# A change to a kernel

A Trainium2 kernel in raw Bass. Each change is traced through the code before it is run; then its result is given, and at the end why.

## The inputs

The reference program's inputs, by name, type and shape:

~~~text
x: float32 [8, 256, 256]
ctx_2048: float32 [8, 77, 512]
mask_BxS2_ik0: int32 [8, 77]
g_xattn: float32 [2]
g_ffn: float32 [2]
L0_xattn_b: float32 [1]
L0_ffn_gate_w: float32 [64, 256]
L0_ffn_gate_bias: float32 [64]
L0_ffn_Wg: float32 [64, 176, 256]
L0_ffn_Wu: float32 [64, 176, 256]
L0_ffn_Wd: float32 [64, 256, 176]
L0_ffn_Sg: float32 [352, 256]
L0_ffn_Su: float32 [352, 256]
L0_ffn_Sd: float32 [256, 352]
L1_xattn_w_qkv: float32 [768, 256]
L1_xattn_w_proj: float32 [256, 256]
L1_xattn_b_proj: float32 [256]
L1_ffn_norm_w: float32 [256]
L1_ffn_w1: float32 [1024, 256]
L1_ffn_w3: float32 [1024, 256]
L1_ffn_w2: float32 [256, 1024]
L1_ffn_gate_w: float32 [8, 256]
L1_ffn_a1: float32 [8, 16, 256]
L1_ffn_b1: float32 [8, 1024, 16]
L1_ffn_a3: float32 [8, 16, 256]
L1_ffn_b3: float32 [8, 1024, 16]
L1_ffn_a2: float32 [8, 16, 1024]
L1_ffn_b2: float32 [8, 256, 16]
~~~

## The kernel

This version passes the check below. Parts that the changes do not touch are left out, as marked.

~~~python
from contextlib import ExitStack
import concourse.bass as bass
from concourse import mybir
F32 = mybir.dt.float32
F32R = mybir.dt.float32r
BF16 = mybir.dt.bfloat16
FP16 = mybir.dt.float16
I32 = mybir.dt.int32
ALU = mybir.AluOpType
ACT = mybir.ActivationFunctionType
AX = mybir.AxisListType.X
P = 128
BATCH, SEQ, D = 8, 256, 256
T = BATCH * SEQ
NT = T // P
TB = SEQ // P
DC = D // P
# ... lines 18 to 26 left out
HPV = 4
GROUPS = H1 // HPV
# ... lines 29 to 32 left out
NG1 = H1 // HG1
# ... lines 34 to 60 left out
AHEAD = 3
# ... lines 62 to 65 left out
class Chain:
    def __init__(self, eng, sem):
        self.eng, self.sem, self.base, self.k = eng, sem, 0, 0
    def at(self, base):
# ... lines 70 to 78 left out
def after(eng, sem, count):
    if not (isinstance(count, int) and count <= 0):
        eng.wait_ge(sem, count)
def bass_flamingo(nc, A, out):
    with ExitStack() as ctx:
# ... lines 84 to 102 left out
        ident = sb("ident", [P, P])
        triE = sb("triE", [P, E1, E1])
        gates = sb("gates", [P, 4])
        tg = sb("tg", [P, 4])
        nS = sb("nS", [P, 2, D])
# ... lines 108 to 166 left out
        with ExitStack() as region:
# ... lines 168 to 177 left out
            wproj = s("wproj", [P, NG1, D])
# ... lines 179 to 182 left out
            rec = s("rec", [P, TB, HPV])
            recX = s("recX", [P, TB, HPV, P // HPV])
# ... lines 185 to 188 left out
            attN = s("attN", [P, NG1, SEQ])
# ... lines 190 to 268 left out
        ps = ctx.enter_context(nc.psum_tensor("ps", [P, 8, 512], F32))
# ... lines 270 to 272 left out
        dve_own, dve_sub, dve_norms, dve_turn, pool_own, pool_turn = (sem(n) for n in ("dve_own", "dve_sub", "dve_norms", "dve_turn", "pool_own", "pool_turn"))
# ... lines 274 to 306 left out
        d_s, d_mx, d_hl, d_nm, d_nd, d_pt, d_exp, d_pv, d_au, d_den, d_rx, d_att, d_pr, d_x = (
            sem(n) for n in ("d_s", "d_mx", "d_hl", "d_nm", "d_nd", "d_pt", "d_exp", "d_pv", "d_au", "d_den", "d_rx", "d_att", "d_pr", "d_x"))
        e_in, e_st, e_sel = (sem(n) for n in ("e_in", "e_st", "e_sel"))
# ... lines 310 to 322 left out
        def col(ap, t):
            return ap[:, bass.ds(t, 1)]
# ... lines 325 to 347 left out
        def table(eng, row, first, n, low, high):
            _, values = nc.values_load_multi_w_load_instructions(
                row[0:1, bass.ds(first, n)], engines=[eng.engine], min_val=low, max_val=high,
                skip_runtime_bounds_check_because="the tables are clamped to these bounds when they are made")
            return values
        EARLY_B, LATE_B = slice(0, NT - 4), slice(NT - 4, NT)
        EARLY_E, LATE_E = slice(0, NT - 2 * TB), slice(NT - 2 * TB, NT)
        def inside(j):
            return not isinstance(j, int) or 0 <= j < NRUN
        def stores_of(q):
# ... lines 358 to 366 stand in the diff
            n = len(FIRST_BANKS) if isinstance(b, int) and b == 0 else 1
            return FIRST_BANKS[j % n], j - n
        def unit_needs(j):
            return -1 if j < U_K else ROWS_OF[j][0] + U_K if j in ROWS_OF else 0
# ... lines 371 to 379 stand in the diff
        def group(b, gi):
            return GROUPS * b + gi
        def first_of(n):
            return 2 * n - 1
        def second_of(n):
            return 2 * n
# ... lines 386 to 389 left out
        def den_bank(b, gi):
            return HEAD_BANK if last_batch(b) and gi > 1 else (TB * HPV * gi + DEN_AT + AHEAD) % SCORE_BANKS
        def att_read(b, gi):
            return ATT_STEPS * (NG1 * b + gi // 2) + 1 + gi % 2
        def away_done(b, gi):
            return ATT_STEPS * (NG1 * b + gi // 2) + (ATT_STEPS if gi % 2 else 1)
# ... lines 396 to 414 stand in the diff
            b, k = (b - 1, k + STEPS) if k < 0 else (b + 1, k - STEPS) if k >= STEPS else (b, k)
            return None if isinstance(b, int) and not 0 <= b < BATCH else (b, k)
        def group_at(b, k, steps):
            n = at_step(b, k - steps)
            return (n[0], n[1] // (TB * HPV)) if n and n[1] % (TB * HPV) == 0 else None
        def units_at(b, k, later=0):
            for j, steps in enumerate(UNIT_AT):
                if steps[-1] < STEPS and k - later in steps and to_come(b + 1):
                    yield b + 1, j, steps.index(k - later), len(steps)
                if steps[-1] >= STEPS and k - later + STEPS in steps and not (isinstance(b, int) and (b == 0 or k >= STEPS)):
                    yield b, j, steps.index(k - later + STEPS), len(steps)
        def to_come(b):
            return not isinstance(b, int) or b < BATCH
        def last_batch(b):
            return isinstance(b, int) and b + 1 == BATCH
# ... lines 430 to 449 left out
        def _(sp):
# ... lines 451 to 484 left out
            for q in range(WSLOT - 1):
                sp.wait_ge(w_ld[q], 32)
                sp.sem_inc(w_ready, 1)
            sp.wait_ge(b_er, 1)
            with sp.Fori(1, E0 // WSLOT) as i:
                for q in range(WSLOT):
# ... lines 491 to 495 left out
                    sp.sem_inc(w_ready, 1)
            sp.wait_ge(w_ld[WSLOT - 1], 32 * E0 // WSLOT)
            sp.sem_inc(w_ready, 1)
# ... lines 499 to 501 left out
            for kind in range(2):
                for q in range(HPV):
                    rows, h = (2 * q + kind) * DH1, HPV * kind + q
                    sp.dma_start(wproj[rows:rows + DH1], A["wproj"][h * DH1:(h + 1) * DH1]).then_inc(ld_d, 16)
# ... lines 506 to 524 left out
            def load_values(b):
                if b >= 2:
                    sp.wait_ge(d_pv, H1 * (b - 1))
                for g in range(NG1):
                    for kind in range(2):
                        sp.dma_start(v1[0:NKEY, b % 2, 0, g, kind, :, kind, :], A["ctx"][b][:, D:2 * D].rearrange("k (g e q d) -> g e k q d", g=NG1, e=2, q=HPV)[g, kind]).then_inc(d_cv[b % 2], 16)
            def store_nT(b):
                sp.wait_ge(e_in, e_copied(b, TB - 1))
# ... lines 533 to 583 left out
        def _(pool):
# ... lines 585 to 638 left out
            def gather(b):
                need = pool.value_load(exp_row[0:1, b:b + 1], min_val=1, max_val=E0)
                pool.wait_ge(w_ready, need)
                pool.sem_inc(pool_turn, 1)
# ... lines 643 to 645 left out
                pool.indirect_dma_start(out=xg[:, b % XS, :], out_offset=None, in_=n1_rows,
                                        in_offset=bass.IndirectOffsetOnAxis(ap=idx[:, b:b + 1], axis=0)).then_inc(c_g[b % XS], 16)
# ... lines 648 to 665 left out
            def gather_row(b, s, r, k):
                u = TOPK * (TB * b + r) + k
                q = TB * s + r
                pool.indirect_dma_start(out=yg[:, q, k, :], out_offset=None, in_=y_rows,
                                        in_offset=bass.IndirectOffsetOnAxis(ap=slotG[:, u:u + 1], axis=0)).then_inc(k_half if (b, r) == (0, 1) and k < HALF_ROWS else k_ld[q], 16)
# ... lines 671 to 676 left out
            def gather_in_turn(b, n, step):
# ... lines 678 to 680 left out
                pool.wait_ge(d_mx, step + AHEAD)
                pool.sem_inc(pool_turn, 1)
# ... lines 683 to 687 left out
            own.at(own.k)
# ... lines 689 to 694 left out
            def split(k):
# ... lines 696 to 706 left out
                def part(ap, j):
                    return ap[:, j:j + 1, :] if 6 <= k < 10 else ap[:, j * RAW // 2:(j + 1) * RAW // 2]
                own.step(pool.tensor_tensor(part(low, 0), part(raw, 0), part(high, 0).bitcast(F32), ALU.subtract))
                pool.tensor_tensor(part(low, 1), part(raw, 1), part(high, 1).bitcast(F32), ALU.subtract).then_inc(r_done, 1)
            def e_power(b):
                pool.wait_ge(e_in, E_STEPS * b + E_VE)
                tiles = slice(TB * b, TB * (b + 1))
                pool.tensor_tensor(r0[:, tiles], ve[:, tiles], half[:, tiles], ALU.pow).then_inc(e_in, 1)
            def context(b, r):
                pool.wait_ge(d_ctx, 16 * b + 16)
                if not (isinstance(b, int) and b < 2):
                    pool.wait_ge(d_pt, EXPS * (b - 1))
                    pool.sem_inc(pool_turn, 1)
                rows = kM[0:DKEY, r, :, 0:NKEY]
                pool.tensor_copy(rows, kraw[0:DKEY]).then_inc(d_ck, 1)
                pool.wait_ge(d_ck, CK * b + 1)
                pool.tensor_tensor(ktmp[0:DKEY], rows.bitcast(F32), klow[0:DKEY].unsqueeze(2).broadcast_to([DKEY, HP1, NKEY]), ALU.mult).then_inc(d_ck, 1)
                pool.wait_ge(d_ck, CK * b + 2)
                pool.tensor_tensor(rows, kraw[0:DKEY], ktmp[0:DKEY], ALU.subtract).then_inc(d_ck, 1)
            def add_bias(b):
                pool.wait_ge(d_n, TB * b + TB)
# ... lines 728 to 738 stand in the diff
            def sum_rows(b, r):
                t, q = TB * b + r, TB * (b % 2) + r
                pool.wait_ge(k_ld[q], landed(b, r))
                pool.wait_ge(k_red, 2 * t)
                own.step(pool.tensor_tensor(yg[:, q, 0:2, :], yg[:, q, 0:2, :], yg[:, q, 4:6, :], ALU.add))
                own.link(pool.tensor_tensor(yg[:, q, 2:4, :], yg[:, q, 2:4, :], yg[:, q, 6:8, :], ALU.add))
# ... lines 745 to 747 left out
            def long_work(b, quarter):
# ... lines 749 to 753 left out
                if last_batch(b) and quarter == 1:
                    f_rest_nT(0)
                if last_batch(b) and quarter == 2:
                    f_masks(0)
                if last_batch(b) and quarter == 3:
                    f_rest_lT(0)
            def pool_batch(b, s, i):
# ... lines 761 to 771 left out
                for n in range(TB * TOPK):
                    at = GATHER_STEP * n
                    if to_come(b + 3):
                        gather_in_turn(b + 3, n, STEPS * b + at)
                    if at in SUM_AFTER and b and to_come(b + 2):
                        sum_rows(b + 2, SUM_AFTER.index(at))
                    if at == (FIRST_VE_AT if b == 0 else VE_AT) and to_come(b + 2):
                        power_d(b + 7, slice(s, s + 1))
                    if at == E_POW_AT and b:
# ... lines 781 to 788 stand in the diff
                    own.link(pool.memset(triE[:], 1.0))
                    pool.affine_select(out=triE[:], in_=triE[:], compare_op=ALU.is_gt, fill=0.0, base=0,
                                       pattern=[[1, E1], [-1, E1]], channel_multiplier=0).then_inc(const_ready, 1)
            def f_masks(b):
                pool.wait_ge(e_sel, SEL_DONE + SEL_STEPS * (TB * b >= EARLY_E.stop))
                after(pool, f_low, LOW_STEPS * b)
                tiles = slice(TB * b, TB * (b + 1))
                for kind in range(3):
                    pool.tensor_copy(maskS[:, kind, :, :].rearrange("p t (e r) -> p t e r", e=E1),
                                     selE[:, kind, tiles, :].unsqueeze(3).broadcast_to([P, TB, E1, R1]))
                pool.tensor_copy(maskS[:, 3, :, :], rho[:, tiles].unsqueeze(2).broadcast_to([P, TB, ER])).then_inc(f_low, 1)
# ... lines 800 to 814 left out
            pool.wait_ge(d_zero, ZERO_PIECES)
            context(0, 0)
            for n in range(NORM_GATHERS, TB * TOPK):
                gather_row(1, 1, *divmod(n, TOPK))
            pool.wait_ge(d_gate, 1)
            add_bias(0)
# ... lines 821 to 828 stand in the diff
                f_masks(b)
                f_rest_lT(b)
        @block.scalar
        def _(act):
            act.wait_ge(ld_small, 64)
            act.activation(tg[:], gates[:], ACT.Tanh).then_inc(tanh_ready, 1)
            def a_copy_nT(t, r):
                act.wait_ge(a_t, t + 1)
                after(act, a_s, t - 1)
                act.copy(nT[:, r, :, :], ps[:, 0, 0:D].rearrange("p (c n) -> p c n", c=DC)).then_inc(a_nT, 1)
# ... lines 839 to 842 left out
            def a_copy_pT(t):
                act.wait_ge(a_pt, t + 1)
                after(act, a_o, t)
                for c in range(DC):
                    act.copy(pTA[:, c * HC0:(c + 1) * HC0, :],
# ... lines 848 to 860 left out
            def b_copy_nT(t):
                r = t % 2
                act.wait_ge(b_t, t + 1)
                act.copy(turned(t), ps[:, 3 * r, 0:D].rearrange("p (c n) -> p c n", c=DC)).then_inc(b_nT, 1)
# ... lines 865 to 870 left out
            def s_y_out(t, r, i):
                act.wait_ge(c_dn, t + 1)
                after(act, s_add, t - 1)
                act.activation(yC[:, r, :], ps[:, 6, 0:D], ACT.Copy, scale=tg[:, 2:3]).then_inc(s_y, 1)
            def s_copy_hT(t):
                act.wait_ge(s_th, t + 1)
                after(act, c_dn, t)
                act.copy(hT[:], ps[0:IC, 4, :].rearrange("p (f c n) -> p f c n", f=2, c=2)).then_inc(s_hT, 1)
# ... lines 879 to 882 left out
            def s_step(t, r, i, tiles=()):
                first = isinstance(t, int) and t == 0
                for f in range(2):
# ... lines 886 to 888 left out
                    act.copy(us[:, f, :], ps[:, 2 + f, I0:GU]).then_inc(s_u, 1)
# ... lines 890 to 911 left out
            def c_copy_xT(b, n):
# ... lines 913 to 916 left out
                act.copy(xT[:, n % 2, :, :], ps[:, n % 2, 0:D].rearrange("p (c n) -> p c n", c=DC)).then_inc(c_xT, 1)
            def store_y(b, n):
                act.wait_ge(c_y, b + 1)
                act.dma_start(y_rows[bass.ds(b * P, P), :], yC[:, n % YS, :]).then_inc(c_st[n % YS], 16)
# ... lines 921 to 943 left out
            def l_copy_hT(n):
# ... lines 945 to 948 left out
                act.copy(hT[:], ps[0:IC, 5, :].rearrange("p (f c n) -> p f c n", f=2, c=2)).then_inc(l_hT, 1)
# ... lines 950 to 961 left out
            def d_unit(b, r, j):
# ... lines 963 to 965 left out
                if j < U_K:
                    i = act.copy(nTD[:], two)
                elif j == U_K:
                    i = act.copy(kqh[:, 0, :, :], two)
                elif j == U_V:
                    for kind in range(2):
                        i = act.copy(v1[:, r, 1:3, :, kind, :, kind, :].rearrange("p t g q d -> p (t g) q d"),
                                     ps[:, bank, :].rearrange("p (t e q d) -> p t e q d", t=TB * NG1, e=2, q=HPV)[:, :, kind, :, :])
                elif j == U_Q:
                    i = act.activation(kqh[:, 1, :, :], two, ACT.Copy, scale=float(DH1) ** -0.5)
                else:
                    m, p = ROWS_OF[j]
                    if m:
                        for h in range(2):
                            rows = slice(h * (P // 2), (P // 2, DKEY)[h])
                            i = act.copy(qP[rows, p:p + 2, h, :], ps[rows, bank, :].rearrange("p (c n) -> p c n", c=DC))
                    else:
                        i = act.copy(kM[0:DKEY, r, p:p + 2, NKEY:NK1], ps[0:DKEY, bank, :].rearrange("p (c n) -> p c n", c=DC))
                i.then_inc(d_ea, 1)
            def d_land(b, gi):
                act.wait_ge(d_nm, first_of(group(b, gi) + 1))
                after(act, d_nd, 16 * XROWS * group(b, gi))
                act.copy(nmT[:], ps[0:XROWS * HPV, 4, SEQ:2 * SEQ]).then_inc(d_nm, 1)
            def d_move(b, gi):
                act.wait_ge(d_nm, second_of(group(b, gi) + 1))
                for m in range(XROWS):
                    act.dma_start(qP[DKEY + m:DKEY + m + 1, 2 * gi:2 * gi + 2, :, :].rearrange("p a e n -> p (a e) n").bitcast(F32), nmT[m * HPV:(m + 1) * HPV, :]).then_inc(d_nd, 16)
            def d_exps(b, gi, i):
# ... lines 994 to 999 stand in the diff
                act.copy(attU[:], ps[:, 4, 0:SEQ]).then_inc(d_au, 1)
            def f_high_nT(b, r, i):
                act.wait_ge(f_ld[r], 16 * (i + 1))
                after(act, f_h, FC1 * (b - 1))
                act.copy(nTE[0][:, r, :, :], nA[:, r, :, :]).then_inc(f_nT, 1)
            def f_copy_masks(b, r):
                act.wait_ge(f_low, LOW_STEPS * b + LOW_TURNED)
                after(act, f_out, OUT_STEPS * (b - 1))
                act.copy(maskT[:, r, 0:2, :], ps[:, 6, :].rearrange("p (k n) -> p k n", k=2))
                act.copy(maskT[:, r, 2:4, :], ps[:, 7, :].rearrange("p (k n) -> p k n", k=2)).then_inc(f_low, 1)
            def f_high_lT(b, r):
                act.wait_ge(f_low, LOW_STEPS * b + LOW_CHOSEN)
                after(act, f_d, FC1 * (b - 1))
                act.copy(lT[0][:, r, :, :, :], lF).then_inc(f_low, 1)
            def f_copy_half():
                act.wait_ge(f_half, 1)
                act.wait_ge(d_ck, CK * BATCH)
                act.copy(maskT[:, 0, 0:2, :], ps[:, HEAD_BANK, :].rearrange("p (k n) -> p k n", k=2)).then_inc(f_half, 1)
            def f_copy_rest():
                act.wait_ge(f_low, LOW_TURNED)
                act.copy(maskT[:, 0, 2:4, :], ps[:, HEAD_BANK, :].rearrange("p (k n) -> p k n", k=2)).then_inc(f_low, 1)
# ... lines 1021 to 1023 left out
            def f_head(k):
                if k == SELECT_AT[0]:
                    e_exp(EARLY_E, 0)
                if k == HEAD_HIGH_AT:
# ... lines 1028 to 1030 left out
                if k == HEAD_HALF_AT + 1:
                    f_copy_half()
                if k == HEAD_TURN_AT + 1:
                    f_copy_rest()
                if k == HEAD_COPY_AT:
                    act.wait_ge(d_pt, EXPS * (BATCH - 1))
                    f_high_lT(0, 0)
            def d_step(b, r, k):
                if n := group_at(b, k, MOVE_AT):
                    d_move(*n)
                if n := group_at(b, k, LAND_AT):
                    d_land(*n)
                for i, at in enumerate(BANK_AT):
                    if n := group_at(b, k, at):
# ... lines 1045 to 1050 stand in the diff
                    if part == parts - 1:
                        d_unit(u, r if u is b else 1 - r, j)
            def d_batch(b, r, i):
                for k in range(STEPS):
                    d_step(b, r, k)
            for j in range(UNITS):
                d_unit(0, 0, j)
            batches(act, d_batch)
            for k in range(STEPS, STEPS + TAIL):
# ... lines 1060 to 1065 left out
            def f_high_g(b, f):
# ... lines 1067 to 1070 left out
                act.copy(gT[0][:, f % 2, :, :], gg[:, f % 2, :, :]).then_inc(f_gh, 1)
                act.wait_ge(f_gs, n + 1)
                act.copy(gsT[0][:, f % 2, :], gsum[:, f % 2, :]).then_inc(f_gsh, 1)
            def f_batch(b, r, i):
                for f in range(FC1):
                    if f == LATE_EXP_AT and isinstance(b, int) and b == 0:
                        e_exp(LATE_E, 1)
                    if f == PREP_AT + 1 and not last_batch(b):
                        f_copy_masks(b + 1, 1 - r)
                    f_silu(b, f, False)
                    if f == LOW_AT + 1 and not last_batch(b):
# ... lines 1082 to 1085 left out
                    if f == OUT_AT and not last_batch(b):
# ... lines 1087 to 1091 left out
        def _(pe):
            def mm(o, lhsT, rhs, start, stop, **kw):
                return pe.matmul(o, lhsT, rhs, start=start, stop=stop, **kw)
            def transpose_n(bank, r):
                for c in range(DC):
                    last = pe.transpose(ps[:, bank, c * P:(c + 1) * P], nS[:, r, c * P:(c + 1) * P], ident[:])
                return last
            pe.wait_ge(const_ready, 2)
            two_idents = ident[:].unsqueeze(1).broadcast_to([P, 2, P])
            def keep_busy(bank, n):
                for _ in range(n):
                    mm(ps[:, bank, 0:2 * P], ident[:], two_idents, True, True)
# ... lines 1104 to 1341 left out
            def d_unit(b, j, parts=(0, 1)):
                bank, last_unit = unit_bank(b, j)
                after(pe, d_ea, UNITS * b + last_unit + 1)
                if last_unit in RESTS:
                    pe.wait_ge(d_el, len(RESTS) * b + RESTS.index(last_unit) + 1)
                if unit_needs(j) > last_unit:
                    pe.wait_ge(d_ea, UNITS * b + unit_needs(j) + 1)
                if j < U_K:
                    pe.wait_ge(d_n, TB * b + TB)
                    for r in range(TB):
                        for c in range(DC):
                            last = pe.transpose(ps[:, bank, (c * TB + r) * P:(c * TB + r + 1) * P], nS[:, r, c * P:(c + 1) * P], ident[:])
                elif j in (U_K, U_Q):
                    at = D if j == U_K else 0
                    for g in parts:
                        for c in range(DC):
                            last = mm(ps[:, bank, g * SEQ:(g + 1) * SEQ], wqkv[:, c, at + g * P:at + (g + 1) * P], nTD[:, c, :], c == 0, c == DC - 1)
                elif j == U_V:
                    for r in parts:
                        for c in range(DC):
                            last = mm(ps[:, bank, r * D:(r + 1) * D], nTD[:, c, r * P:(r + 1) * P], wqkv[:, c, 2 * D:3 * D], c == 0, c == DC - 1)
                else:
                    m, p0 = ROWS_OF[j]
# ... lines 1365 to 1367 left out
                    for e in range(2):
                        p = p0 + e
                        o = ps[:, bank, e * SEQ:(e + 1) * SEQ]
                        mm(o, place[:, 2 - 2 * m, p % NPAR, :], kqh[:, m, p // NPAR, :], True, False)
                        last = mm(o, place[:, 3 - 2 * m, p % NPAR, :], kql[:, m, p // NPAR, :], False, True)
                if 1 in parts:
                    last.then_inc(d_p, 1)
            def d_scores(b, k, s):
                h, t = k // TB, k % TB
                if k % (TB * HPV) == 0:
# ... lines 1378 to 1380 left out
                after(pe, d_mx, STEPS * b + k - SCORE_BANKS + 1)
                mm(ps[:, k % SCORE_BANKS, 0:NKP], qP[0:DKEY, h // 2, h % 2, t * P:(t + 1) * P], kM[0:DKEY, s, h // 2, :], True, True).then_inc(d_s, 1)
            KEYS_AT = (0, NKEY, NKEY + P)
            def d_turn_max(b, gi):
                pe.wait_ge(d_hl, 2 * group(b, gi) + 2)
                after(pe, d_nm, second_of(group(b, gi)))
                after(pe, d_au, group(b, gi) - 1)
                for t in range(TB):
                    last = pe.transpose(ps[0:XROWS * HPV, 4, SEQ + t * P:SEQ + (t + 1) * P], hl[:, gi % 2, t, :, :].rearrange("p x q -> p (x q)").bitcast(F32), ident[:])
                last.then_inc(d_nm, 1)
            def d_across(b, gi, i, s):
                if i == 0:
                    pe.wait_ge(d_nd, 16 * XROWS * (group(b, gi) + 1))
                after(pe, d_exp, EXPS * b + BANKS * gi + i - 2)
                for half in range(2):
                    h, c = HPV * gi + (2 * i + half) // 3, (2 * i + half) % 3
                    last = mm(ps[:, 5 + i % 3, half * SEQ:(half + 1) * SEQ], kM[:, s, h // 2, KEYS_AT[c]:KEYS_AT[c] + P], qP[:, h // 2, h % 2, :], True, True)
                last.then_inc(d_pt, 1)
            def d_values(b, gi, s, i):
# ... lines 1400 to 1402 left out
                after(pe, d_au, group(b, gi))
                after(pe, d_nm, second_of(min(group(b, gi) + 2, GROUPS * BATCH) if isinstance(b, int) else group(b, gi) + 2))
                for c, rows in enumerate((NKEY, P, P)):
                    for q in range(HPV):
                        last = mm(ps[32 * q:32 * (q + 1), 4, 0:SEQ], v1[0:rows, s, c, gi // 2, gi % 2, q, :, :].rearrange("p a d -> p (a d)"),
                                  pT[0:rows, pT_slot(gi, q // 2), q % 2, c, :], c == 0, c == 2, skip_group_check=True)
                        if c == 2:
                            last.then_inc(d_pv, 1)
            def d_dens(b, gi):
                pe.wait_ge(d_au, group(b, gi) + 1)
                after(pe, d_den, second_of(group(b, gi)))
# ... lines 1414 to 1420 stand in the diff
                last.then_inc(d_den, 1)
            def d_return(b, gi):
                pe.wait_ge(d_rx, first_of(group(b, gi) + 1))
                after(pe, d_att, att_read(b, gi - 1) if gi else ATT_STEPS * NG1 * b)
                after(pe, d_x, TB * b)
                if gi and not (isinstance(b, int) and b == 0):
                    pe.wait_ge(e_in, E_STEPS * b)
# ... lines 1428 to 1448 stand in the diff
                for r in range(TB):
                    for c in range(DC):
                        last = mm(ps[:, bank, at + r * E1:at + (r + 1) * E1], nTs[:, c, r * P:(r + 1) * P], ga13[:, c, 0:E1], c == 0, c == DC - 1)
                last.then_inc(e_in, 1)
            def head_masks(kind):
                for j in range(2):
                    for t in range(TB):
                        at = j * SEQ + t * P
                        last = pe.transpose(ps[:, HEAD_BANK, at:at + P], maskS[:, kind + j, t, :], ident[:])
                return last
            def f_head(k):
                if k == HEAD_HALF_AT:
# ... lines 1461 to 1464 left out
                if k == HEAD_TURN_AT:
                    pe.wait_ge(f_half, 2)
                    head_masks(2).then_inc(f_low, 1)
                if k == HEAD_RANKS_AT:
                    f_ranks(0, 0, HEAD_BANK)
            def f_ranks(b, r, bank):
                pe.wait_ge(f_low, LOW_STEPS * b + LOW_COPIED)
                for m in range(2):
                    for c in range(DC):
                        last = mm(ps[:, bank, m * SEQ:(m + 1) * SEQ], ga13[:, c, E1 + m * ER:E1 + (m + 1) * ER],
                                  nA[:, r, c, :], c == 0, c == DC - 1)
                last.then_inc(f_low, 1)
            def split_products(o, stationary, moving, start, stop, **kw):
                for n, (a, b) in enumerate(((0, 0), (0, 1), (1, 0))):
                    last = mm(o, stationary[a], moving[b], start and n == 0, stop and n == 2, **kw)
                return last
            def f_base(b, r, f, m):
                for c in range(DC):
                    split_products(ps[:, f % 4, m * SEQ:(m + 1) * SEQ], [w[:, m, c, f * P:(f + 1) * P] for w in w13],
                                   [n[:, r, c, :] for n in nTE], m == 0 and c == 0, False, skip_group_check=True)
            def d_step(b, s, i, k):
                if n := group_at(b, k, DEN_AT):
                    d_dens(*n)
                if n := at_step(b, k + AHEAD):
                    d_scores(*n, s if k + AHEAD < STEPS else 1 - s)
                if n := group_at(b, k, TURN_AT):
                    d_turn_max(*n)
                for bank, at in enumerate(BANK_AT):
                    if n := group_at(b, k, at):
                        d_across(*n, bank, s if n[0] is b else 1 - s)
                if n := group_at(b, k, VALUES_AT):
                    d_values(*n, s if n[0] is b else 1 - s, i if n[0] is b or s else i - 1)
# ... lines 1497 to 1509 stand in the diff
                    f_head(k)
            def d_batch(b, s, i):
                for k in range(STEPS):
                    d_step(b, s, i, k)
            pe.wait_ge(d_zero, ZERO_PIECES)
            for j in range(UNITS):
                d_unit(0, j)
            for k in range(AHEAD):
# ... lines 1518 to 1523 left out
                    f_base(0, 0, f, m)
            pe.wait_ge(r_done, 12)
            pe.wait_ge(f_nT, NT_LOW)
            pe.wait_ge(d_mx, STEPS * BATCH)
            for k in range(STEPS, STEPS + TAIL):
# ... lines 1529 to 1541 stand in the diff
            def late_turn():
                pe.wait_ge(e_in, E_STEPS * (BATCH - 1) + E_NORMED[1])
                for r in range(TB):
                    for c in range(DC):
                        last = pe.transpose(ps[:, 6, r * D + c * P:r * D + (c + 1) * P], nS[:, r, c * P:(c + 1) * P], ident[:])
                    last.then_inc(e_in, 1)
            def f_masks(b):
                if isinstance(b, int) and b == 1:
                    pe.wait_ge(e_in, E_STEPS * BATCH)
                pe.wait_ge(f_low, LOW_STEPS * b + LOW_MASKS)
                for kind in range(4):
                    for t in range(TB):
                        at = (kind % 2) * SEQ + t * P
                        last = pe.transpose(ps[:, 6 + kind // 2, at:at + P], maskS[:, kind, t, :], ident[:])
                last.then_inc(f_low, 1)
            def f_low_rank(r, f, m, which):
                return split_products(ps[:, f % 4, m * SEQ:(m + 1) * SEQ], [w[:, m, f * P:(f + 1) * P] for w in b13],
                                      [n[:, r, which, m, :] for n in lT], False, True, skip_group_check=True)
# ... lines 1560 to 1569 left out
            def f_free(b, f):
                if f == 0:
                    pe.wait_ge(f_nT, NT_STEPS * b + NT_LOW)
                if f == 3 and isinstance(b, int) and b == 0:
                    pe.wait_ge(d_x, NT)
# ... lines 1575 to 1580 left out
            def f_down(b, f):
# ... lines 1582 to 1589 left out
                for t in range(TB):
                    last = split_products(ps[:, 4, t * D:(t + 1) * D], [g[:, f % 2, t * P:(t + 1) * P] for g in gsT],
                                          [w[:, f, ER:ER + D] for w in aw2], f == 0 and t == 0, False, skip_group_check=True)
                last.then_inc(f_dn, 1)
            def f_low_out(b):
                pe.wait_ge(f_out, OUT_STEPS * b + OUT_ADDED)
                for t in range(TB):
                    last = mm(ps[:, 4, t * D:(t + 1) * D], um[:, 0, t * P:(t + 1) * P], b2T[:], False, True, skip_group_check=True)
# ... lines 1598 to 1622 left out
        def _(dve):
# ... lines 1624 to 1697 left out
            def a_step(t, r, i):
# ... lines 1699 to 1712 left out
                dve.tensor_tensor(oA[:], o[:, :, 0:DH0], recA[:].unsqueeze(2).broadcast_to([P, H0, DH0]), ALU.mult).then_inc(a_od, 1)
# ... lines 1714 to 1757 left out
            def choose(tiles):
# ... lines 1759 to 1798 left out
                dve.tensor_tensor(rw_, rw_, ssum_.unsqueeze(2).broadcast_to([P, nt, E0]), ALU.mult).then_inc(b_rw, 1)
# ... lines 1800 to 1871 left out
            def c_step(j, i, n):
                dve.wait_ge(c_g[n % XS], 16 * (turn(i, n, XS) + 1))
                after(dve, c_y, j - XS + 1)
                dve.tensor_scalar(wS[:, n % XS:n % XS + 1], xg[:, n % XS, bass.ds(D - 1 + regs["expert"][n], 1)], 0.0, None, ALU.add).then_inc(c_w, 1)
# ... lines 1876 to 1883 left out
            def clear(n):
# ... lines 1885 to 1896 left out
                elif n == 11:
                    dve.tensor_reduce(rec[:], ident[:].rearrange("p (q e d) -> p e q d", q=HPV, e=2), AX, ALU.add).then_inc(d_zero, 1)
                elif n == 12:
                    dve.wait_ge(d_zero, n)
                    dve.tensor_reduce(halves[:], rec[:], AX, ALU.add).then_inc(d_zero, 1)
# ... lines 1902 to 1908 left out
            def e_ve_in(b):
# ... lines 1910 to 1913 left out
                dve.tensor_scalar(ve[:, tiles], rr[:, tiles], LN_EPS * RMS_EPS, None, ALU.add).then_inc(e_in, 1)
# ... lines 1915 to 1917 left out
            def e_norm(b, r):
                dve.wait_ge(d_p, min(UNITS * (b + 2) + 1, UNITS * BATCH))
                after(dve, e_in, E_STEPS * b)
                norm(TB * b + r, r, rr).then_inc(e_in, 1)
            def e_copy(b, r, bank, at):
                dve.wait_ge(e_in, e_turned(b, r))
                after(dve, e_st, 16 * b)
                dve.wait_ge(ld_e, 16 * 5)
                dve.tensor_tensor(nTs[:, :, r * P:(r + 1) * P], ps[:, bank, at:at + D].rearrange("p (c n) -> p c n", c=DC),
                                  nwP[:].unsqueeze(2).broadcast_to([P, DC, P]), ALU.mult).then_inc(e_in, 1)
            def e_take(b, bank, at):
                dve.wait_ge(e_in, E_STEPS * b + E_LOGITS)
                dve.tensor_copy(lg[:, TB * b:TB * (b + 1), :], ps[:, bank, at:at + TB * E1].rearrange("p (t e) -> p t e", t=TB)).then_inc(e_in, 1)
            def select(tiles, phase, gt, eq, part):
# ... lines 1932 to 1938 left out
                if part == 0:
                    dve.wait_ge(e_in, E_STEPS * (tiles.stop // TB))
# ... lines 1941 to 1980 left out
            def d_reduce(b, s, r, part):
# ... lines 1982 to 1985 left out
                cols = slice(part * D // 2, (part + 1) * D // 2)
                dve.tensor_reduce(ysum[:, q, cols], yg[:, q, :, cols].rearrange("p k d -> p d k"), AX, ALU.add).then_inc(k_red, 1)
            def d_sum(b, s, r):
                t = TB * b + r
                sub.at(sum_step(b) + r)
                dve.wait_ge(k_red, 2 * t + 2)
                dve.scalar_tensor_tensor(out=x[:, bass.ds(t, 1), :], in0=ysum[:, TB * s + r, None, :], scalar=tg[:, 2:3],
                                         in1=x[:, bass.ds(t, 1), :], op0=ALU.mult, op1=ALU.add).then_inc(k_used, 1)
                dve.wait_ge(k_used, t + 1)
                sub.step(dve.bn_stats(stD[:, s, r, :], x[:, bass.ds(t, 1), :].rearrange("p t d -> p (t d)")))
            def d_ve(b, s):
                sub.at(sum_step(b) + TB)
# ... lines 1998 to 2002 left out
            def d_rstd(b, s):
                sub.at(sum_step(b) + 2 * TB)
                newton(pow_ready, b + 5, r0D[:, s, :], r1D[:, s, :], veD[:, s, :], rstdD[:, s, :], 1.0, sub)
            def d_norm(b, s):
                for r in range(TB):
                    after(dve, d_p, UNITS * (b - 1) + 1)
                    after(dve, e_in, E_STEPS * (b - 2))
                    dve.tensor_scalar(nS[:, r, None, :], x[:, bass.ds(TB * b + r, 1), :], mvD[:, s, r, 0:1],
                                      rstdD[:, s, r:r + 1], ALU.subtract, ALU.mult).then_inc(d_n, 1)
            def d_rest(b, j):
                dve.wait_ge(d_ea, UNITS * b + j + 1)
                m = int(j == U_Q)
# ... lines 2015 to 2017 left out
            def d_max(b, k):
                gi, q, t = k // TB // HPV, k // TB % HPV, k % TB
                dve.wait_ge(d_s, STEPS * b + k + 1)
                dve.tensor_reduce(nmx[:, gi % 2, t, q:q + 1], ps[:, k % SCORE_BANKS, 0:NK1], AX, ALU.max, negate=True).then_inc(d_mx, 1)
            def d_split_max(b, gi):
                n = group(b, gi)
                dve.wait_ge(d_mx, STEPS * b + TB * HPV * (gi + 1))
# ... lines 2025 to 2028 left out
            def d_recs(b, gi):
                dve.wait_ge(d_den, first_of(group(b, gi) + 1))
                if n := at_step(b, TB * HPV * gi + DEN_AT + AHEAD):
                    dve.wait_ge(d_s, STEPS * n[0] + n[1] + 1)
                after(dve, d_rx, first_of(group(b, gi)) if not isinstance(b, int) or group(b, gi) else 0)
                dve.reciprocal(rec[:].rearrange("p t h -> p (t h)"), ps[:, den_bank(b, gi), NKP:NKP + TB * HPV]).then_inc(d_den, 1)
            def d_att_out(b, gi):
                g, kind = divmod(gi, 2)
                dve.wait_ge(d_rx, second_of(group(b, gi) + 1))
                if kind == 0:
                    after(dve, d_pr, TB * b)
                dve.scalar_tensor_tensor(out=attU[:] if kind else attN[:, g, :], in0=attU[:], scalar=halves[:, kind:kind + 1],
                                         in1=ps[:, 3, 0:SEQ], op0=ALU.mult, op1=ALU.mult).then_inc(d_att, 1)
                if kind:
                    dve.wait_ge(d_att, att_read(b, gi))
                    dve.tensor_tensor(attN[:, g, :], attN[:, g, :], attU[:], ALU.add).then_inc(d_att, 1)
# ... lines 2045 to 2053 stand in the diff
            def second_batch(k):
                if k in SECOND_REDUCE_AT:
                    d_reduce(1, 1, *divmod(SECOND_REDUCE_AT.index(k), 2))
                for r in range(TB):
                    if k == SECOND_SUMS_AT[r]:
                        d_sum(1, 1, r)
# ... lines 2060 to 2063 left out
            def e_step(b, k):
                if k == E_VE_AT:
                    e_ve_in(b)
                if k == E_RSTD_AT:
                    e_rstd(b)
                for r in range(TB):
# ... lines 2070 to 2076 stand in the diff
                dve.wait_ge(f_low, LOW_STEPS * b + LOW_RANKS)
                both = ps[:, bank, :].rearrange("p (m n) -> p m n", m=2)
                for which, kind in enumerate((0, 2)):
                    last = dve.tensor_tensor(lF[:, which, :, :], both, maskT[:, r, kind, None, :].broadcast_to([P, 2, SEQ]), ALU.mult)
                last.then_inc(f_low, 1)
            def d_step(b, k):
                if n := group_at(b, k, DEN_AT):
                    d_recs(*n)
                if n := at_step(b, k + AHEAD):
                    d_max(*n)
                if n := group_at(b, k, SPLIT_AT):
                    d_split_max(*n)
                if n := group_at(b, k, ATT_AT):
                    d_att_out(*n)
            def d_batch(b, r, i):
                for k in range(STEPS):
# ... lines 2093 to 2095 left out
                    if k == (SECOND_NORM_AT if b == 0 else 0) and not last_batch(b):
                        d_norm(b + 1, 1 - r)
                    if to_come(b + 2):
                        reduce_at, sums_at, ve_at = (FIRST_REDUCE_AT, FIRST_SUMS_AT, FIRST_VE_AT) if b == 0 else (REDUCE_AT, SUMS_AT, VE_AT)
                        if k in reduce_at and b == 0:
                            d_reduce(b + 2, r, *divmod(reduce_at.index(k), 2))
                        if k in sums_at:
                            d_sum(b + 2, r, sums_at.index(k))
# ... lines 2104 to 2107 left out
                    for t in range(TB):
                        if k == RES_AT[t] and not (isinstance(b, int) and b == 0):
# ... lines 2110 to 2112 left out
                    if last_batch(b):
                        if k == SELECT_AT[0]:
                            dve.wait_ge(d_p, UNITS * BATCH)
                            dve.wait_ge(d_pt, EXPS * (BATCH - 1))
                        if k in SELECT_AT:
                            select(EARLY_E, 0, gtE, eqE, SELECT_AT.index(k))
                        if k == HEAD_LOW_AT:
                            f_low_in(0, 0, HEAD_BANK)
                    for j in RESTS:
                        if k == UNIT_AT[j][-1] + 2 and not last_batch(b):
                            d_rest(b + 1, j)
            dve.tensor_scalar(bproj[:], bproj[:], tg[:, 1:2], None, ALU.mult).then_inc(d_gate, 1)
# ... lines 2125 to 2127 left out
            def l_sum(n):
                t = NEARLY + n
                dve.wait_ge(l_dn, n + 1)
                dve.scalar_tensor_tensor(out=x[:, t:t + 1, :], in0=ps[:, 6 + n % 2, None, 0:D], scalar=tg[:, 2:3],
# ... lines 2132 to 2150 left out
            def d_first(b):
                for part in range(2):
                    d_reduce(b, b, 0, part)
# ... lines 2154 to 2159 left out
            d_norm(0, 0)
            for j in RESTS:
                d_rest(0, j)
            for k in range(AHEAD):
                d_max(0, k)
            for b in range(BATCH):
                d_batch(b, b % 2, b // 2)
            for k in range(STEPS, STEPS + TAIL):
                d_step(BATCH - 1, k)
            for t in range(TB):
                d_residual(BATCH - 1, t)
            e_ve_in(BATCH - 1)
            e_rstd(BATCH - 1)
            for r in range(TB):
                e_norm(BATCH - 1, r)
            total[0] += NT
            def f_gated(b, f, second):
                n = chunk(b, f)
# ... lines 2178 to 2201 left out
            def f_result(b):
                dve.wait_ge(f_out, OUT_STEPS * b + OUT_DONE)
                after(dve, o_st, 16 * b)
                for r in range(TB):
                    t = TB * b + r
                    dve.scalar_tensor_tensor(out=yE[:, r, None, :], in0=ps[:, 4, None, r * D:(r + 1) * D], scalar=wE[:, 0, bass.ds(t, 1)],
                                             in1=x[:, bass.ds(t, 1), :], op0=ALU.mult, op1=ALU.add).then_inc(f_y, 1)
            def f_batch(b, r, i):
                for f in range(FC1):
                    if isinstance(b, int) and b == 0:
                        for s in range(TB):
                            if f == LATE_TURN_AT + 1:
                                e_copy(BATCH - 1, s, 6, s * D)
                        if f == LATE_LOGITS_AT + 1:
                            e_take(BATCH - 1, 7, 0)
                        for part in LATE_SELECT_AT.get(f, ()):
                            select(LATE_E, 1, gtL, eqL, part)
                    if f == OUT_AT and not (isinstance(b, int) and b == 0):
                        f_low_mid(b - 1, 1 - r)
                    if f == LOW_AT + 1 and not last_batch(b):
                        f_low_in(b + 1, 1 - r, 6)
# ... lines 2223 to 2244 left out
        for part in range(3):
# ... lines 2246 to 2297 left out
~~~

## The check

Each version is built for the chip and then run in the instruction-level simulator with its race detector on. The run must end, and the outputs must be finite and agree with the reference within bounds. A version can fail by a data race, a semaphore race, a deadlock, NaN or inf, wrong values, a read of memory that it has not written, or a refusal by the build. The simulator fills memory that was never written with NaN and refuses most reads of bytes that still belong to an earlier tile.

## Change 1, to the kernel above

~~~diff
--- before.py
+++ after.py
@@ -358,9 +358,9 @@
             return (NRUN - q + YS - 1) // YS
         STEPS = TB * H1
         CK = 3
-        U_K, U_Q, U_V = 1, 2, 5
-        ROWS_OF = {3: (0, 0), 4: (1, 0), 6: (0, 2), 7: (1, 2), 8: (0, 4), 9: (0, 6), 10: (1, 4), 11: (1, 6)}
-        UNIT_AT = ((11,), (13, 14), (16, 17), (19,), (21,), (23, 24), (26,), (28,), (33,), (35,), (37,), (40,))
+        U_K, U_Q, U_V = 1, 2, 6
+        ROWS_OF = {3: (0, 0), 4: (1, 0), 5: (0, 2), 7: (1, 2), 8: (0, 4), 9: (0, 6), 10: (1, 4), 11: (1, 6)}
+        UNIT_AT = ((12,), (14, 15), (18, 19), (22,), (24,), (26,), (28, 29), (33,), (35,), (37,), (39,), (43,))
         RESTS = (U_K, U_Q)
         FIRST_BANKS = (2, 5, 6)
         def unit_bank(b, j):
@@ -371,9 +371,9 @@
         def rows_units(h0):
             return max(j for j, (_, p) in ROWS_OF.items() if 2 * p <= h0)
         SCORE_BANKS = 2
-        TURN_AT, LAND_AT, MOVE_AT = 6, 7, 8
-        BANK_AT = (10, 11, 12, 14, 15, 16)
-        VALUES_AT, AWAY_AT, DEN_AT, SPREAD_AT, RETURN_AT, ATT_AT = 18, 19, 21, 22, 24, 25
+        TURN_AT, LAND_AT, MOVE_AT = 7, 8, 9
+        BANK_AT = (12, 13, 14, 16, 17, 18)
+        VALUES_AT, AWAY_AT, DEN_AT, SPREAD_AT, RETURN_AT, ATT_AT = 20, 21, 23, 24, 26, 27
         SPLIT_AT = 5
         TAIL = (GROUPS - 1) * TB * HPV + ATT_AT + 1 - STEPS
         ATT_STEPS = 3
@@ -396,19 +396,19 @@
         REDUCE_AT, SUMS_AT, VE_AT, RSTD_AT = (9, 11, 14, 16), (13, 15), 20, 28
         FIRST_REDUCE_AT, FIRST_SUMS_AT, FIRST_VE_AT = (11, 13, 16, 18), (15, 20), 22
         SECOND_REDUCE_AT, SECOND_SUMS_AT, SECOND_VE_AT, SECOND_RSTD_AT, SECOND_NORM_AT = (0, 1, 2, 3), (4, 4), 5, 8, 9
-        PROJ_AT, RES_AT = ((18, 19), (20, 21)), (20, 22)
-        E_VE_AT, E_POW_AT, E_RSTD_AT, E_NORM_AT = 22, 24, 25, (26, 26)
-        E_TURN_AT, E_COPY_AT, E_LOGITS_AT, E_TAKE_AT = (27, 29), (28, 30), 31, 31
+        PROJ_AT, RES_AT = (20, 21), (22, 23)
+        E_VE_AT, E_POW_AT, E_RSTD_AT, E_NORM_AT = 23, 24, 26, (26, 27)
+        E_TURN_AT, E_COPY_AT, E_LOGITS_AT, E_TAKE_AT = 28, (29, 29), 30, 31
         ZERO_PIECES = 13
-        SELECT_AT = tuple(range(10, 21))
-        HEAD_HIGH_AT, HEAD_HALF_AT, HEAD_TURN_AT, HEAD_RANKS_AT, HEAD_LOW_AT, HEAD_COPY_AT = 13, 25, 27, 29, 31, 33
+        SELECT_AT = tuple(range(14, 25))
+        HEAD_HIGH_AT, HEAD_HALF_AT, HEAD_TURN_AT, HEAD_RANKS_AT, HEAD_LOW_AT, HEAD_COPY_AT = 14, 28, 30, 32, 34, 36
         HEAD_BANK = 2
         E_VE, E_POW, E_NORMED, E_LOGITS, E_TAKEN, E_STEPS = 1, 2, (3, 4), 9, 10, 10
         SEL_LESS, SEL_EXP, SEL_DONE, SEL_STEPS = 1, 2, 3, 3
         def e_turned(b, r):
-            return E_STEPS * b + (6 if last_batch(b) else 5 + 2 * r)
+            return E_STEPS * b + 6
         def e_copied(b, r):
-            return E_STEPS * b + (7 + r if last_batch(b) else 6 + 2 * r)
+            return E_STEPS * b + 7 + r
         LATE_TURN_AT, LATE_LOGITS_AT, LATE_EXP_AT = 1, 2, 5
         LATE_SELECT_AT = {4: (0,), 5: (1, 2, 3), 6: (4, 5, 6), 7: (7, 8, 9, 10)}
         def at_step(b, k):
@@ -728,11 +728,6 @@
                 for r in range(TB):
                     rows = x[:, bass.ds(TB * b + r, 1), :].rearrange("p t d -> p (t d)")
                     pool.tensor_tensor(rows, rows, bproj[:], ALU.add).then_inc(d_bias, 1)
-            def spread_rec(b, gi):
-                pool.wait_ge(d_den, second_of(group(b, gi) + 1))
-                after(pool, d_rx, second_of(group(b, gi)))
-                pool.sem_inc(pool_turn, 1)
-                pool.tensor_copy(recX[:], rec[:].unsqueeze(3).broadcast_to([P, TB, HPV, P // HPV])).then_inc(d_rx, 1)
             GATHER_STEP = STEPS // (TB * TOPK)
             SUM_AFTER = (6, 10)
             CONTEXT_AT = 10
@@ -781,8 +776,6 @@
                         e_power(b - 1)
                     if at == CONTEXT_AT and b and to_come(b + 1):
                         context(b + 1, 1 - s)
-                    if n_at := group_at(b, at, SPREAD_AT):
-                        spread_rec(*n_at)
                     if (n + 1) % 4 == 0:
                         long_work(b, n // 4)
                 if b == BATCH - 2:
@@ -821,8 +814,6 @@
             context(1, 1)
             for b in range(BATCH):
                 pool_batch(b, b % 2, b // 2)
-            for gi in range(2, GROUPS):
-                spread_rec(BATCH - 1, gi)
             e_power(BATCH - 1)
             for b in range(1, BATCH):
                 f_rest_nT(b)
@@ -994,6 +985,10 @@
                 act.wait_ge(d_pt, EXPS * b + BANKS * gi + i + 1)
                 after(act, d_pv, H1 * b + HPV * (gi if i >= 3 else gi - 1))
                 act.activation(pT_bank(gi, i), ps[:, 5 + i % 3, :], ACT.Exp).then_inc(d_exp, 1)
+            def d_spread(b, gi):
+                act.wait_ge(d_den, second_of(group(b, gi) + 1))
+                after(act, d_rx, second_of(group(b, gi)))
+                act.copy(recX[:], rec[:].unsqueeze(3).broadcast_to([P, TB, HPV, P // HPV])).then_inc(d_rx, 1)
             def d_away(b, gi):
                 act.wait_ge(d_pv, H1 * b + HPV * (gi + 1))
                 after(act, d_att, away_done(b, gi - 1) if gi else ATT_STEPS * NG1 * b)
@@ -1045,6 +1040,8 @@
                         d_exps(*n, i)
                 if n := group_at(b, k, AWAY_AT):
                     d_away(*n)
+                if n := group_at(b, k, SPREAD_AT):
+                    d_spread(*n)
                 if last_batch(b):
                     f_head(k)
                 for u, j, part, parts in units_at(b, k, 1):
@@ -1414,7 +1411,8 @@
                 if den_bank(b, gi) == HEAD_BANK:
                     pe.wait_ge(f_low, LOW_CHOSEN)
                 else:
-                    pe.wait_ge(d_mx, STEPS * b + TB * HPV * gi + DEN_AT + AHEAD - 1)
+                    before = TB * HPV * gi + DEN_AT + AHEAD - 1
+                    pe.wait_ge(d_mx, STEPS * b + (min(before, STEPS) if last_batch(b) else before))
                 ones_at = ident[:].rearrange("p (q e d) -> p q e d", q=HPV, e=2)
                 for t in range(TB):
                     last = mm(ps[:, den_bank(b, gi), NKP + HPV * t:NKP + HPV * (t + 1)], attU[:, t * P:(t + 1) * P], ones_at[:, :, 1 - gi % 2, 0], True, True)
@@ -1428,21 +1426,20 @@
                 for t in range(TB):
                     last = pe.transpose(ps[:, 3, t * P:(t + 1) * P], recX[:, t, :, :].rearrange("p h n -> p (h n)"), ident[:])
                 last.then_inc(d_rx, 1)
-            def d_project(b, t, part):
-                if part == 0:
-                    pe.wait_ge(d_att, ATT_STEPS * NG1 * (b + 1))
-                    after(pe, d_x, TB * b + t)
-                for g in range(part * NG1 // 2, (part + 1) * NG1 // 2):
-                    last = mm(ps[:, 3, D:2 * D], attN[:, g, t * P:(t + 1) * P], wproj[:, g, :], g == 0, g == NG1 - 1)
-                if part:
-                    last.then_inc(d_pr, 1)
-            def e_turn(b, r):
-                pe.wait_ge(e_in, E_STEPS * b + E_NORMED[1] if r == 0 else e_copied(b, 0))
+            def d_project(b, t):
+                pe.wait_ge(d_att, ATT_STEPS * NG1 * (b + 1))
+                after(pe, d_x, TB * b)
+                for g in range(NG1):
+                    last = mm(ps[:, 3, t * D:(t + 1) * D], attN[:, g, t * P:(t + 1) * P], wproj[:, g, :], g == 0, g == NG1 - 1, skip_group_check=True)
+                last.then_inc(d_pr, 1)
+            def e_turn(b):
+                pe.wait_ge(e_in, E_STEPS * b + E_NORMED[1])
                 pe.wait_ge(d_x, TB * (b + 1))
                 pe.wait_ge(d_att, att_read(b + 1, 0))
-                for c in range(DC):
-                    last = pe.transpose(ps[:, 3, D + c * P:D + (c + 1) * P], nS[:, r, c * P:(c + 1) * P], ident[:])
-                last.then_inc(e_in, 1)
+                for r in range(TB):
+                    for c in range(DC):
+                        last = pe.transpose(ps[:, 3, r * D + c * P:r * D + (c + 1) * P], nS[:, r, c * P:(c + 1) * P], ident[:])
+                    last.then_inc(e_in, 1)
             def e_logits(b, bank, at):
                 pe.wait_ge(ld_e, 16 * 5)
                 pe.wait_ge(e_in, e_copied(b, TB - 1))
@@ -1497,13 +1494,13 @@
                 if n := group_at(b, k, RETURN_AT):
                     d_return(*n)
                 for t in range(TB):
-                    if k in PROJ_AT[t] and not (isinstance(b, int) and b == 0):
-                        d_project(b - 1, t, PROJ_AT[t].index(k))
+                    if k == PROJ_AT[t] and not (isinstance(b, int) and b == 0):
+                        d_project(b - 1, t)
                 for u, j, part, parts in units_at(b, k):
                     d_unit(u, j, (part,) if parts > 1 else (0, 1))
                 if not (isinstance(b, int) and b == 0):
-                    if k in E_TURN_AT:
-                        e_turn(b - 1, E_TURN_AT.index(k))
+                    if k == E_TURN_AT:
+                        e_turn(b - 1)
                     if k == E_LOGITS_AT:
                         e_logits(b - 1, 3, D)
                 if last_batch(b):
@@ -1529,13 +1526,11 @@
                 d_step(BATCH - 1, 1, (BATCH - 1) // 2, k)
                 if k in BASE_AT:
                     f_base(0, 0, *divmod(BASE_AT.index(k), 2))
-            d_project(BATCH - 1, 0, 0)
-            d_project(BATCH - 1, 0, 1)
             pe.wait_ge(f_low, LOW_CHOSEN)
             pe.wait_ge(d_den, second_of(GROUPS * BATCH))
             first_base(2)
-            d_project(BATCH - 1, 1, 0)
-            d_project(BATCH - 1, 1, 1)
+            for t in range(TB):
+                d_project(BATCH - 1, t)
             pe.wait_ge(d_exp, EXPS * BATCH)
             pe.wait_ge(d_au, GROUPS * BATCH)
             pe.wait_ge(d_nm, second_of(GROUPS * BATCH))
@@ -2045,9 +2040,9 @@
             def d_residual(b, r):
                 t = TB * b + r
                 own.at(total[0] + t)
-                dve.wait_ge(d_pr, t + 1)
+                dve.wait_ge(d_pr, TB * (b + 1))
                 dve.wait_ge(d_bias, t + 1)
-                dve.scalar_tensor_tensor(out=x[:, bass.ds(t, 1), :], in0=ps[:, 3, None, D:2 * D], scalar=tg[:, 1:2],
+                dve.scalar_tensor_tensor(out=x[:, bass.ds(t, 1), :], in0=ps[:, 3, None, r * D:(r + 1) * D], scalar=tg[:, 1:2],
                                          in1=x[:, bass.ds(t, 1), :], op0=ALU.mult, op1=ALU.add).then_inc(d_x, 1)
                 dve.wait_ge(d_x, t + 1)
                 own.step(tile_stats(t))
@@ -2070,7 +2065,7 @@
                     if k == E_NORM_AT[r]:
                         e_norm(b, r)
                     if k == E_COPY_AT[r]:
-                        e_copy(b, r, 3, D)
+                        e_copy(b, r, 3, r * D)
                 if k == E_TAKE_AT:
                     e_take(b, 3, D)
             def f_low_in(b, r, bank):
~~~

### Trace

1. Hunks in order.
 - Units: `U_V` goes 5→6, `ROWS_OF` moves (0, 2) from unit 6 to unit 5, and `UNIT_AT` is later (PSUM bank 2; `d_p`, `d_ea`, `d_el`).
 - Group pipeline: `TURN_AT` to `ATT_AT` move later (banks 0, 1, 3, 4, 5-7).
 - Tail-of-batch constants: `PROJ_AT`, `RES_AT`, the `E_*_AT` set, `SELECT_AT`, the `HEAD_*_AT` set, `e_turned`, `e_copied`.
 - Pool: `spread_rec` and its three uses go (`recX`, `d_rx`, `pool_turn`).
 - Scalar: `d_spread` is added and called.
 - PE: `d_dens` bounds its `d_mx` wait; `d_project` and `e_turn` use all of bank 3; calls follow.
 - DVE: `d_residual` and `e_copy` read bank 3 at `r * D`.

2. Sizes. `ROWS_OF` covers pairs 0 to 7, two heads each, and unit V views 512 columns as `t=TB * NG1, e=2, q=HPV` with DH1 columns. D = 256 gives H1 = 16 with DH1 = 16, so GROUPS = 4, NG1 = 2, STEPS = TB * H1 = 32. TAIL = 24 + 27 + 1 - 32 = 20, so tail steps are k = 32..51.

3. Units. Do row units arrive before their scores? `rows_units` gives 4, 7, 10, 11 for groups 0 to 3, as before. Unit 7 is at 33, step 1 of its own batch, copied at 2; group 1's scores start at step 8 - 3 = 5. Units 8 and 10 are at steps 3 and 7, needed at 13; units 9 and 11 at 5 and 11, needed at 21. Bank 2 reuse: unit 2 at 18 needs `d_rest` 1 at 15 + 2 = 17; unit 3 at 22 needs `d_rest` 2 at 21. The next batch's unit 0 at 12 needs unit 11's copy at Scalar step 12. Scalar's `d_exps` at 12 needs only `d_across`, which PE issues before its units. This closes.

4. Does single-buffered `qP` survive? Unit 4 (pairs 0, 1) is issued at 24, after group 0's last across at 18. Unit 10 is at step 7, after group 2's last across at 34 = step 2. Unit 11 is at step 11, after group 3's at 42 = step 10. The Scalar waits before these copies are left out, but schedule order is kept.

5. Bank 4. `d_values` at 20, `d_away` at 21, group gi+2's `d_turn_max` at 23, its `d_land` at 24, the next values at 28. `after(pe, d_au, group(b, gi) - 1)` and the `d_nm` wait in `d_values` order each pair of engines. Closed.

6. Spread on Scalar. `rec` is written by `dve.reciprocal`, second of the `d_den` pair; `d_spread` waits `second_of(group + 1)`. `recX` is free after `after(act, d_rx, second_of(group))`, and the copy raises `d_rx` to first_of(group + 1), which `d_return` waits for. The operand has three free dims, SBUF to SBUF, legal on this engine. Old `pool_turn` increments go; any counted wait on it would be in left-out lines.

7. Bank 3. `d_project` at 20 and 21 waits for all six `d_att` of its batch; the last `d_att_out` is at 51 = step 19. The second tile's `start` clears the bank's bits; the Trainium skill's PSUM page says that clears bits and not data, so tile 0's finished sum stays. `d_residual` waits `d_pr` for both tiles, so it does not meet a PE write in that bank. `d_return` at 26 waits `after(pe, d_x, TB * b)`, met by residuals at 22 and 23. `e_turn` at 28 waits `att_read(b + 1, 0)`, met at 27.

8. `e_in` per batch: VE 1, POW 2, norms 3 and 4, turns 5 and 6, copies 7 and 8, logits 9, take 10. `e_turned` = 6 and `e_copied` = 7 + r match. `E_POW_AT` stays 24, an even step that Pool visits.

9. `d_dens` bank. (8 gi + 23 + 3) % 2 = 0. For batch 7, gi = 1, before = 8 + 23 + 3 - 1 = 33 exceeds the 32 maxima left, so `min(before, STEPS)` avoids an impossible wait. Then step 31 writes bank 0, read by `d_recs(7, 1)`. `d_return(7, 1)` has moved from 32 to 34, so an `f_base` at 32 or 33 could meet that read in bank 0; `BASE_AT` is left out, so this stays open.

10. The head of the last phase. Who runs each `HEAD_*` step? PE calls `f_head(k)` inside its `d_step`, so 28, 30 and 32 are all visited, 32 in the tail. Scalar calls `f_head(k)` inside `d_step` too; its tail body is left out, but old `HEAD_COPY_AT` = 33 already lay there.

11. DVE differs. `if k == HEAD_LOW_AT: f_low_in(0, 0, HEAD_BANK)` stands inside `d_batch`, under `for k in range(STEPS)`, so k is 0..31. The old value 31 was the last trip. The new value is 34. Does the tail pick it up? The DVE tail is `for k in range(STEPS, STEPS + TAIL): d_step(BATCH - 1, k)`, and DVE's `d_step` holds only `d_recs`, `d_max`, `d_split_max` and `d_att_out`, printed without a gap. So `f_low_in(0, 0, HEAD_BANK)` is never emitted. The other printed call, in `f_batch`, is `f_low_in(b + 1, 1 - r, 6)`, which starts at batch 1 and comes after the D tail.

12. Follow it. PE's `f_ranks(0, 0, HEAD_BANK)` at 32 raises `f_low` to the ranks level. The next increment is the one ending `f_low_in`, `last.then_inc(f_low, 1)`. At step 39 PE runs `d_dens(7, 2)`, whose bank is `HEAD_BANK` since gi > 1, and executes `pe.wait_ge(f_low, LOW_CHOSEN)`. Can another increment reach it? Scalar's `f_high_lT(0, 0)` itself waits `LOW_STEPS * b + LOW_CHOSEN` before incrementing. Pool's `f_rest_lT(0)` splits that `lT`, though its body is left out. DVE, at its step 39, waits in `d_recs(7, 2)` for `d_den` from that same PE `d_dens`, and so never reaches `f_batch`. Every path waits for the missing instruction.

13. `SELECT_AT` = 14..24 stays below 32, so all eleven selects run. Its first waits (`d_p` for all units, reached at step 11; `d_pt` of batch 6, reached at step 10) are met. Pool's `f_masks(0)` at step 22 merely waits until DVE step 24. No fault there.

14. Weighing. The bank 0 question of step 9 is possible but rests on an unseen constant. The lost `f_low_in` is certain on any schedule: `f_low` stops one short of `LOW_CHOSEN`, PE stops in `d_dens(7, 2)`, and DVE and Scalar stop behind it. The forecast is a hang in the tail of the last batch.

Verdict before the run: it deadlocks (chance of passing: 3 in 100).

### Result

The version deadlocked.

~~~text
DeadlockException: Deadlock detected!
simulate(): machine quiescent with 9 timeline(s) still parked — deadlock:
  Core 0: ACT waits for PL, PL waits for ACT.
  The program has branches, so an instruction said to be still to come may never run.
  Core 0: ACT is stuck at I-6744 (TensorCopy, kernel.py:1008): f_low (Sem235) is 4 and must be >= 5. PL I-4620 (TensorTensor, kernel.py:800) would add 1, but PL is stuck at it; 30 more instructions would add to it.
  Core 0: PL is stuck at I-4620 (TensorTensor, kernel.py:800): f_low (Sem235) is 4 and must be >= 6. ACT I-6744 (TensorCopy, kernel.py:1008) would add 1, but ACT is stuck at it; 30 more instructions would add to it.
  Core 0: SP is stuck at I-503 (DMACopy, kernel.py:533): e_in (Sem228) is 70 and must be >= 78. DVE I-24077 (TensorScalarPtr, kernel.py:1909) would add 1, but comes 17 instructions after I-24049, where DVE is stuck; 9 more instructions would add to it.
  Core 0: PE is stuck at I-19523 (EventSemaphore, just before kernel.py:1091): d_au (Sem222) is 30 and must be >= 31. ACT I-6750 (TensorCopy, kernel.py:995) would add 1, but comes 4 instructions after I-6744, where ACT is stuck; 1 more instruction would add to it.
  Core 0: DVE is stuck at I-24049 (EventSemaphore, just before kernel.py:2029): d_den (Sem223) is 60 and must be >= 61. PE I-19525 (Matmult, kernel.py:1091) would add 1, but comes
~~~

## Trying a fix

Steps 11 and 12 found this: `f_low` is 4 where ACT's `f_high_lT` needs 5, because `HEAD_LOW_AT` = 34 lies outside DVE's `range(STEPS)`. The repair emits `f_low_in(0, 0, HEAD_BANK)` in DVE's tail, after PE's ranks at 32.

~~~diff
--- before.py
+++ after.py
@@ -2162,4 +2162,6 @@
             for k in range(STEPS, STEPS + TAIL):
                 d_step(BATCH - 1, k)
+                if k == HEAD_LOW_AT:
+                    f_low_in(0, 0, HEAD_BANK)
             for t in range(TB):
                 d_residual(BATCH - 1, t)
~~~

DVE at tail step 34 takes `f_low` from 4 to 5, before it waits at 39 for `d_dens(7, 2)`. ACT then reaches 6, Pool goes on, and PE passes `LOW_CHOSEN`. PE's ranks at 32 need nothing from DVE's step 34, so no cycle arises. The main risk is the race left open in step 9, between `f_base` and the bank 0 read of `d_recs(7, 1)`; it rests on the unseen `BASE_AT`. Passing is more likely than not. Chance of passing: 74 in 100.

The patched version passed the check.

The run confirms that the missing call was the fault and that no second fault in the simulator hid behind it; the patched version was not run on a chip. It cures the fault: DVE now runs `f_low_in` at step 34, with no wait added but the one inside `f_low_in` and the whole change kept. The test `if k == HEAD_LOW_AT` inside `d_batch` is now dead code and could go. Step 9's risk brought no reported race.

## Why change 1 failed

The deciding rule is in the code: a constant tested inside `for k in range(STEPS)` can only fire for k = 0 to 31, and an increment whose instruction is never emitted cannot come later. In the passing kernel the old `HEAD_LOW_AT` = 31 was the loop's last trip, so the call was emitted without any help from the tail.

The cycle that the message draws between Scalar and Pool is only a symptom: neither of them should supply the fifth increment. A chip would hang as well: the Trainium skill's page on debugging hangs lists unsatisfiable semaphore waits as a cause.

The trace in hindsight. The forecast was right. Step 11 decided it. Step 12 is false where PE "executes `pe.wait_ge(f_low, LOW_CHOSEN)`": `d_dens` first runs `pe.wait_ge(d_au, group(b, gi) + 1)`, and the message shows PE stuck there, 30 against 31, because Scalar's `d_away(7, 2)` at 16 + 21 = 37 comes after its stop at 36. Step 14 is false in "DVE and Scalar stop behind it": Scalar stops by itself, and PE stops behind Scalar. Step 1 miscounts: the diff removes the definition of `spread_rec` and two calls of it, not three uses. Step 3 is false in "needs only `d_across`": `d_exps` also has `after(act, d_pv, ...)`, which group 2's values of the batch before meet at 16 + 20 = 36, step 4. Step 9's doubt about `BASE_AT` rested on left-out lines; the patched version adds no order there and passes the simulator, which settles nothing for the chip. Steps 3, 4, 6, 10 and 12 also touched left-out lines.

To carry over. When a schedule constant moves past the end of a loop, check on every engine that tests it whether the loop or its tail still reaches the new value. Here PE and Scalar test their own `HEAD_*_AT` constants in `f_head`, called from `d_step`, which still runs in the tail, while the DVE, the one engine printed as testing `HEAD_LOW_AT`, tested it only in `d_batch`.
